# A change to a kernel

A Trainium2 kernel in Tile. Each change is traced through the code before it is run; then its result is given, and at the end why.

## The inputs

From the reference program:

~~~python
kernel_name = 'mk_seq_postln_d4_jaxref_r8_ac17f0'
~~~

The reference program's inputs, by name, type and shape:

~~~text
L0_attn_x: float32 [8, 256, 128]
L0_attn_ig_w: float32 [8, 16, 16]
L0_attn_ig_b: float32 [8, 16]
L0_attn_ag_w: float32 [8, 16, 16]
L0_attn_ag_b: float32 [8, 16]
L0_attn_a_param: float32 [128]
L0_ffn_wqkv: float32 [2, 128, 1536]
L0_ffn_q_scale: float32 [2, 64]
L0_ffn_k_scale: float32 [2, 64]
L0_ffn_wo: float32 [2, 512, 128]
L0_ffn_ln_g: float32 [2, 128]
L0_ffn_ln_b: float32 [2, 128]
L0_ffn_w1: float32 [2, 128, 682]
L0_ffn_b1: float32 [2, 682]
L0_ffn_w2: float32 [2, 341, 128]
L0_ffn_b2: float32 [2, 128]
L1_attn_W_in: float32 [128, 512]
L1_attn_conv_w: float32 [256, 1, 4]
L1_attn_conv_b: float32 [256]
L1_attn_W_xproj: float32 [256, 33]
L1_attn_w_dt: float32 [256]
L1_attn_b_dt: float32 [256]
L1_attn_A_log: float32 [256, 16]
L1_attn_D_param: float32 [256]
L1_attn_W_out: float32 [256, 128]
L1_ffn_w_router: float32 [128, 32]
L1_ffn_w_gate: float32 [32, 128, 128]
L1_ffn_w_up: float32 [32, 128, 128]
L1_ffn_w_down: float32 [32, 128, 128]
L2_attn_la_wqs: float32 [16, 128, 64]
L2_attn_la_wks: float32 [16, 128, 64]
L2_attn_la_wvs: float32 [16, 128, 64]
L2_attn_la_pw: float32 [1024, 128]
L2_attn_la_pb: float32 [128]
L2_attn_la_g: float32 [128]
L2_attn_la_b: float32 [128]
L2_attn_lf_w1: float32 [128, 512]
L2_attn_lf_b1: float32 [512]
L2_attn_lf_w2: float32 [512, 128]
L2_attn_lf_b2: float32 [128]
L2_attn_lf_g: float32 [128]
L2_attn_lf_b: float32 [128]
L2_attn_sa_wqs: float32 [16, 128, 64]
L2_attn_sa_wks: float32 [16, 128, 64]
L2_attn_sa_wvs: float32 [16, 128, 64]
L2_attn_sa_pw: float32 [1024, 128]
L2_attn_sa_pb: float32 [128]
L2_attn_sa_g: float32 [128]
L2_attn_sa_b: float32 [128]
L2_attn_pf_w1: float32 [128, 512]
L2_attn_pf_b1: float32 [512]
L2_attn_pf_w2: float32 [512, 128]
L2_attn_pf_b2: float32 [128]
L2_attn_pf_g: float32 [128]
L2_attn_pf_b: float32 [128]
L2_ffn_router_w: float32 [8, 128]
L2_ffn_rg: float32 [8, 128, 512]
L2_ffn_ru: float32 [8, 128, 512]
L2_ffn_rd: float32 [8, 512, 128]
L2_ffn_sg: float32 [128, 1024]
L2_ffn_su: float32 [128, 1024]
L2_ffn_sd: float32 [1024, 128]
L3_attn_w_qkv: float32 [128, 384]
L3_attn_w_o: float32 [128, 128]
L3_attn_log_xi: float32 [16]
L3_ffn_weight: float32 [128, 128]
L3_ffn_alpha: float32 [1]
L3_ffn_bias: float32 [128]
~~~

## The kernel

This version passes the check below. Parts that the changes do not touch are left out, as marked.

~~~python
from collections import deque
from contextlib import ExitStack, contextmanager
from itertools import chain
import numpy as np
import concourse.bass as bass
import concourse.tile as tile
from concourse import mybir
from concourse.masks import make_identity
from concourse._compat import with_exitstack
F32 = mybir.dt.float32
BF = mybir.dt.bfloat16
I32 = mybir.dt.int32
# ... lines 13 to 15 left out
PSUM = bass.MemoryType.PSUM
DRAM = bass.MemoryType.DRAM
P = 128
B = 8
S = 256
T = B * S
NT = T // P
EPS = 1e-5
NEG = -1.0e30
_V = {}
def _vcols():
    n = 0
    def add(name, k=1):
# ... lines 29 to 54 left out
    add("bias")
# ... lines 56 to 59 left out
def _tables():
    f = np.float32
    cols, n = [], 0
    def add(name, a):
        nonlocal n
        a = np.asarray(a, f)
        _C[name] = (n, n + a.shape[1])
        n += a.shape[1]
        cols.append(a)
# ... lines 69 to 79 left out
    tiles = lambda a: a.reshape(2, P, 64).transpose(1, 0, 2).reshape(P, P)
# ... lines 81 to 83 left out
    c3, s3 = np.cos(th), np.sin(th)
    cc, ss = np.ones((P, S), f), np.zeros((P, S), f)
    for h in range(16):
        if (h % 4) >> 1 & 1:
            for m in range(4):
                for odd in range(2):
                    cc[8 * h + 2 * m + odd] = c3[:, m]
                    ss[8 * h + 2 * m + odd] = s3[:, m] if odd else -s3[:, m]
    add("c3", cc)
    add("s3", ss)
# ... lines 94 to 101 left out
    def madd(name, a):
        nonlocal m
        a = np.asarray(a, f)
        _M[name] = (m, m + a.shape[1])
        m += a.shape[1]
        mcols.append(a)
# ... lines 108 to 118 left out
def _layout(d):
    d = {k: np.asarray(v) for k, v in d.items()}
    f = np.float32
    out = {}
    out["x"] = d["L0_attn_x"].reshape(T, P).T
    vec = np.zeros((P, _V["n"]), f)
    def put(name, a):
        a = np.asarray(a).reshape(-1)
# ... lines 127 to 139 left out
    put("convw", d["L1_attn_conv_w"].reshape(2, P, 4).transpose(0, 2, 1))
# ... lines 141 to 144 left out
    put("alog", d["L1_attn_A_log"].reshape(2, P, 16).transpose(0, 2, 1))
# ... lines 146 to 151 left out
    for r in range(3):
        vec[r::64, _V["lxi"] : _V["lxi"] + 4] = d["L3_attn_log_xi"].reshape(2, 8)[:, 1::2]
    put("alpha", np.repeat(d["L3_ffn_alpha"], P))
    put("bias", d["L3_ffn_bias"])
# ... lines 156 to 158 left out
    for h in range(8):
        r = slice(16 * h, 16 * h + 16)
        wg[r, 0, r] = d["L0_attn_ig_w"][h]
        wg[r, 1, r] = d["L0_attn_ag_w"][h]
    out["wg"] = wg.reshape(P, 2 * P)
    def chunks(w):
# ... lines 165 to 167 left out
        return a.reshape(k, P, -1).transpose(1, 0, 2).reshape(P, -1)
    scales = [d["L0_ffn_" + n] for n in ("q_scale", "k_scale")]
    out["qks"] = np.stack([a for s in scales for a in (s, np.roll(s, 32, 1))], 1).reshape(1, 512)
# ... lines 171 to 176 left out
    out["w1"] = np.concatenate(
        [d["L1_attn_W_in"], chunks(d["L1_attn_W_xproj"]), chunks(d["L1_attn_W_out"]), d["L1_ffn_w_router"], d["L2_ffn_router_w"].T], 1
    )
    for n in ("gate", "up", "down"):
        out[f"e1{n}"] = d[f"L1_ffn_w_{n}"]
    lay, ffn = [], []
    for a, m in (("la", "lf"), ("sa", "pf")):
        for n in ("wqs", "wks", "wvs"):
            lay.append(chunks(d[f"L2_attn_{a}_{n}"].transpose(0, 2, 1).reshape(1024, P)))
        lay.append(chunks(d[f"L2_attn_{a}_pw"]))
        ffn += [d[f"L2_attn_{m}_w1"], chunks(d[f"L2_attn_{m}_w2"])]
# ... lines 188 to 193 stand in the diff
    w = d["L3_attn_w_qkv"]
    pairs = w[:, :256].reshape(P, -1, 2)[:, :, ::-1].reshape(P, 256)
    out["w3"] = np.concatenate([w, pairs, d["L3_attn_w_o"], d["L3_ffn_weight"].T], 1)
    return {k: np.ascontiguousarray(v) for k, v in out.items()}
def interleave(gens, depth, lag, follow=None, follow_lag=0.0, extra=()):
    gens, live, t0 = list(gens), [], 0.0
    waiting, free, second = deque(), 0.0, [[0.0, g] for g in extra]
    while gens or live or second or waiting:
        while gens and len(live) < depth:
            live.append([t0, gens.pop(0)])
            t0 += lag
        while waiting and len(second) < 2:
            t, value = waiting.popleft()
            second.append([max(t, free), follow(value)])
# ... lines 208 to 211 left out
        except StopIteration as end:
# ... lines 213 to 217 left out
            if follow:
                waiting.append((t0, end.value))
def on_pe(gens, depth, extra=()):
    gens, live, free = list(gens), [[0.0, g] for g in extra], 0.0
    depth += len(live)
    while gens or live:
        while gens and len(live) < depth:
            live.append([free, gens.pop(0)])
# ... lines 226 to 234 left out
class _Kernel:
    def __init__(self, ctx, tc, ins, out):
        self.tc, self.nc, self.ins, self.out = tc, tc.nc, ins, out
# ... lines 238 to 240 left out
        self.right = lambda name, scope=ctx, bufs=1: scope.enter_context(
            tc.tile_pool(reuse_waits="tile", name=name, bufs=bufs, side="right")
# ... lines 243 to 245 left out
        self.dram = pool("dram", space=DRAM)
# ... lines 247 to 250 left out
        n = ins["w0"].shape[1] // 2
        self.w0 = self.right("w0", self.scope).tile([P, 2, n], F32, name="w_local")
        self.x = self.xs.tile([P, T], F32, tag="x", name="x_in")
        nc.sync.dma_start(self.x, ins["x"])
# ... lines 255 to 257 left out
        self.one = const.tile([P, 1], F32, name="one")
        nc.gpsimd.memset(self.one, 1.0)
        self.wg = const.tile([P, 2, P], F32, name="wg")
        nc.sync.dma_start(self.wg, ins["wg"].rearrange("p (a b) -> p a b", a=2))
        self.vec = const.tile([P, _V["n"]], F32, name="vec")
        nc.sync.dma_start(self.vec, ins["vec"])
        self.rot = const.tile([P, 512], F32, name="rot_table")
        nc.sync.dma_start(self.rot, ins["cst"][:, slice(*_C["rot"])])
        r = slice(_C["iota32"][0], _C["n"])
        self.rt = const.tile([P, r.stop - r.start], F32, name="route_tables")
        nc.sync.dma_start(self.rt, ins["cst"][:, r])
        self.msk = const.tile([P, _M["n"]], BF, name="msk")
        nc.gpsimd.dma_start(self.msk, ins["msk"])
        self.ident = const.tile([P, P], F32, name="ident")
        make_identity(nc, self.ident)
        self.centre = const.tile([P, P], F32, name="centre")
        nc.vector.tensor_scalar(self.centre, self.ident, -1.0 / P, None, ALU.add)
        self.identb = const.tile([P, P], BF, name="identb")
        nc.vector.tensor_copy(self.identb, self.ident)
# ... lines 277 to 287 left out
        self.gate2 = const.tile([P, 2, NT], F32, name="gate2")
# ... lines 289 to 291 left out
        for l in range(2):
            nc.sync.dma_start(self.w0[:, l, :], ins["w0"][:, l * n : (l + 1) * n])
        self.w1 = const.tile([P, ins["w1"].shape[1]], F32, name="w1")
        nc.sync.dma_start(self.w1, ins["w1"])
        self.places = [self.dram.tile([2560, P], F32, name=f"places{i}") for i in range(2)]
        self.scatters = [], []
    def v(self, name, j=0, n=1):
        c = _V[name] + j
        return self.vec[:, c : c + n]
# ... lines 301 to 308 left out
    def banks(self, **tags):
        with self.tc.tile_pool(reuse_waits="tile", name="ps", bufs=1, space=PSUM) as self.ps:
            self.tags = tags
            yield
    def psum(self, tag="M", name="ps", n=512):
        return self.ps.tile([P, n], F32, tag=tag, name=name, bufs=self.tags[tag])
    def mm(self, out, lhsT, rhs, start=True, stop=True):
        return self.nc.tensor.matmul(out, lhsT, rhs, start=start, stop=stop)
    def issue_after(self, later, earlier):
        for i in later:
            self.tc.add_manual_dep(
                i.ins,
                earlier.ins.name,
                mybir.DependencyInfo(mybir.DependencyClass.NoSync, mybir.DependencyReason.DATA),
                reason="issue order",
            )
    def wait_for(self, later, earlier):
        self.tc.add_manual_dep(
            later.ins,
            earlier.ins.name,
            mybir.DependencyInfo(mybir.DependencyClass.Sync, mybir.DependencyReason.DATA),
            reason="rows of one tensor",
        )
    def exp_ln(self, last=None):
        i = self.nc.scalar.preload_act_table_set("natural_log_exp_and_others")
        if last is not None:
            self.issue_after([i], last)
        self.tc.keep_in_program_order(i)
        return i
    def layernorm(self, *args, **kw):
        for _ in self.layernorm_steps(*args, **kw):
            pass
    def layernorm_steps(self, pool, src, dst, eps=EPS, tag="ln", steps=False):
        nc = self.nc
        n = src.shape[-1]
        if not steps and n <= S:
            ps = self.psum(name="ln")
            xc, var = ps[:, 0:n], ps[:, S : S + n]
            self.mm(xc, self.centre, src)
            sq = pool.tile([P, n], F32, tag=tag + "sq", name="ln_sq", bufs=2)
            nc.scalar.activation(sq, xc, AF.Square)
            self.mm(var, self.mean, sq)
            rs = pool.tile([P, n], F32, tag=tag + "rs", name="ln_rs", bufs=2)
            nc.scalar.activation(rs, var, AF.Ln, bias=eps)
            nc.scalar.activation(rs, rs, AF.Exp, scale=-0.5)
            nc.vector.tensor_mul(dst, xc, rs)
            return
        mean = self.psum(name="ln_mean")[:, :n]
        self.mm(mean, self.mean, src)
        xc = pool.tile([P, n], F32, tag=tag + "xc", name="ln_xc")
        nc.vector.tensor_sub(xc, src, mean)
        sq = pool.tile([P, n], F32, tag=tag + "sq", name="ln_sq")
        nc.scalar.activation(sq, xc, AF.Square)
        yield
        var = self.psum(name="ln_var")[:, :n]
        self.mm(var, self.mean, sq)
        rs = pool.tile([P, n], F32, tag=tag + "rs", name="ln_rs")
        nc.scalar.activation(rs, var, AF.Ln, bias=eps)
# ... lines 367 to 372 stand in the diff
        nc.vector.tensor_reduce(nm, sc, AX.X, ALU.max, negate=True)
        e = work.tile([P, groups, keys], F32, tag=tag, name="e")
        sm = small.tile([P, groups], F32, tag="sm", name="sm")
        for g in range(groups):
            nc.scalar.activation(e[:, g, :], sc[:, g, :], AF.Exp, bias=nm[:, g : g + 1], accum_out=sm[:, g : g + 1])
        rc = small.tile([P, groups], F32, tag="rc", name="rc")
        nc.vector.reciprocal(rc, sm)
        return e, rc
    def transposed(self, work, src, tag="pt"):
        pt = self.psum("B", "pt")
        for j in range(4):
            self.last = self.nc.tensor.transpose(pt[:, j * P : (j + 1) * P], src[:, j * P : (j + 1) * P], self.ident)
# ... lines 385 to 387 left out
    def rglru(self):
        nc, tc = self.nc, self.tc
        self.y = self.xs.tile([P, T], F32, tag="x", name="x_rglru")
        with tc.tile_pool(reuse_waits="tile", name="l0", bufs=1) as w, tc.tile_pool(reuse_waits="tile", name="l0t", bufs=2) as wk:
# ... lines 392 to 396 left out
            self.cleared = [
                nc.sync.dma_start(p.rearrange("(p g a) d -> p g (a d)", g=5, p=P), zero.unsqueeze(1).to_broadcast([P, 5, 512]))
# ... lines 399 to 403 left out
    def rglru_group(self, b0, tiles, work):
        nc = self.nc
        cols = slice(b0 * S, (b0 + 4) * S)
# ... lines 407 to 409 left out
        gx, ga, sh, pp = tiles
        flat = lambda a: a.rearrange("p b s -> p (b s)")
        nc.gpsimd.memset(sh[:, :, 0:1], 1.0)
        for i in range(2):
            bs = slice(2 * i, 2 * i + 2)
            for k, (dst, bias) in enumerate(((gx, "igb"), (ga, "agb"))):
                ps = self.psum("M", "gate")
                self.mm(ps, self.wg[:, k, :], flat(x[:, bs]))
                last = nc.scalar.activation(flat(dst[:, bs]), ps, AF.Sigmoid, bias=self.v(bias))
# ... lines 419 to 421 left out
        nc.scalar.activation(sh[:, :, 1:S], ga[:, :, 0 : S - 1], AF.Exp, scale=c1)
        nc.scalar.activation(ga, ga, AF.Exp, scale=c2)
        for b in range(4):
            nc.vector.tensor_tensor_scan(pp[:, b], sh[:, b], self.zero.to_broadcast([P, S]), 1.0, ALU.mult, ALU.add)
# ... lines 426 to 428 left out
        nc.scalar.activation(ga, ga, AF.Ln)
        nc.scalar.activation(ga, ga, AF.Exp, scale=0.5)
# ... lines 431 to 435 left out
        for b in range(4):
            nc.vector.tensor_tensor_scan(ga[:, b], self.one.to_broadcast([P, S]), gx[:, b], 0.0, ALU.mult, ALU.add)
# ... lines 438 to 443 left out
    def softplus(self, pool, src, n, tag, scale=1.0, bias=0.0):
        nc = self.nc
        e = pool.tile([P, n], F32, tag=tag + "e", name="sp_e")
        nc.scalar.activation(e, src, AF.Abs, scale=scale, bias=bias)
        nc.scalar.activation(e, e, AF.Exp, scale=-1.0)
        l = pool.tile([P, n], F32, tag=tag + "l", name="sp_l")
        nc.scalar.activation(l, e, AF.Ln, bias=1.0)
# ... lines 451 to 454 left out
        nc.scalar.activation(t, src, AF.Relu, scale=scale, bias=bias)
        nc.vector.tensor_add(l, l, t)
        return l
    def shift(self, dst, src):
        nc = self.nc
        nc.gpsimd.tensor_copy(dst[0:64, :], src[0:64, :])
        nc.gpsimd.memset(dst[64:P, 0:1], 0.0)
        nc.scalar.copy(dst[64:P, 1:S], src[64:P, 0 : S - 1])
    def local_qk(self, l, h, w, rot, work, local, small, pools):
        nc = self.nc
        ss = small.tile([P, 4, 8], F32, tag="ss", name="ss")
        rn = small.tile([P, 4, 8], F32, tag="rn", name="rn")
        ts = []
        for n in range(2):
            for t in range(2):
# ... lines 470 to 473 left out
                nc.vector.tensor_reduce(ss[:, 2 * n + t, :], sq, AX.X, ALU.add)
                t1 = local.tile([P, 8, 64], F32, tag="t1", name="t1", bufs=3)
                t2 = local.tile([P, 8, 2, 32], F32, tag="t2", name="t2", bufs=3)
                table = lambda k: rot[:, l, 2 * n + k, t, :].unsqueeze(1).to_broadcast([P, 8, 64])
# ... lines 478 to 480 left out
                ts.append((t1, t2.rearrange("p h a d -> p h (a d)")))
                yield 2.0
            r = slice(2 * n, 2 * n + 2)
            nc.gpsimd.tensor_scalar(ss[:, r], ss[:, r], 1e-24, None, ALU.max)
            nc.scalar.activation(rn[:, r], ss[:, r], AF.Ln, scale=65536.0)
            nc.scalar.activation(rn[:, r], rn[:, r], AF.Exp, scale=-0.5)
            dst = pools.tile([P, 4, S], F32, tag="qk"[n], name="qk"[n])
            for t in range(2):
                t1, t2 = ts.pop(0)
# ... lines 490 to 492 left out
                if n:
                    nc.gpsimd.tensor_tensor(t1, t1, rn[:, 2 + t, :].unsqueeze(2).to_broadcast([P, 8, 64]), ALU.mult)
                for c in range(4):
                    cols = slice(c * P, (c + 1) * P)
                    nc.tensor.transpose(ps[:, cols], f1[:, cols], self.ident)
                nc.scalar.copy(dst[:, :, t * P : (t + 1) * P], ps.rearrange("p (c t) -> p c t", c=4))
            if n:
                k = dst
            else:
                q = dst
            yield 1.5
        return q, k, rn
    def local_attention(self, l, h, w, rot, work, local, small, pools):
        nc = self.nc
        q, k, rn = yield from self.local_qk(l, h, w, rot, work, local, small, pools)
        v = pools.tile([P, 3, 512], F32, tag="v", name="v")
        for a in range(3):
            ps = self.psum("Q", "vps")
            self.mm(ps, h[:, 64 * a : 64 * a + P], w[:, l, 1024:1536])
            nc.scalar.copy(v[:, a, :], ps)
        yield 1.5
        ot = pools.tile([P, 4, S], F32, tag="ot", name="ot")
        parts = (((0, P, 0, 0),), ((128, 64, 64, 1), (192, 64, 128, 2)))
        for t in range(2):
            mask = self.m("band")[:, t * P : (t + 1) * P].unsqueeze(1).to_broadcast([P, 4, P])
# ... lines 518 to 520 left out
            for g in range(4):
                for q0, n, k0, _ in parts[t]:
                    for j in range(2):
                        r = slice(64 * j, 64 * j + 64)
# ... lines 525 to 532 left out
            for j in range(2):
                for g in range(4):
                    nc.scalar.activation(
                        e[:, j, g, :], scs[:, j, g, :], AF.Exp, bias=nm[:, j, g : g + 1], scale=rq[:, j, g : g + 1], accum_out=sm[:, j, g : g + 1]
# ... lines 537 to 539 left out
            nc.gpsimd.tensor_tensor(e, e, rc.unsqueeze(3).to_broadcast([P, 2, 4, P]), ALU.mult)
            yield 4.0
            pts = [self.transposed(local, e[:, j].rearrange("p g k -> p (g k)")) for j in range(2)]
            o = self.psum("M", "o").rearrange("p (c t) -> p c t", c=4)
            for g in range(4):
                for q0, n, _, a in parts[t]:
                    qs = slice(q0 - t * P, q0 - t * P + n)
# ... lines 547 to 549 left out
            nc.scalar.copy(ot[:, :, t * P : (t + 1) * P], o)
            yield 3.0
        return ot
    def local_block(self, l, x, w, rot, work, local, small, pools):
        nc = self.nc
        wo = w[:, l, 1536:2048].rearrange("p (c f) -> p c f", c=4)
# ... lines 556 to 560 left out
        ot = yield from self.local_attention(l, h, w, rot, work, local, small, pools)
        ps = self.psum("M", "wo")
        for c in range(4):
            self.mm(ps[:, 0:S], wo[:, c, :], ot[:, c, :], c == 0, c == 3)
# ... lines 565 to 573 left out
        gs = [self.psum("M", "g") for _ in range(2)]
# ... lines 575 to 577 left out
        with self.tc.high_priority():
            for c in range(3):
                last = nc.scalar.activation(ge[0 : size(c), c, :], part(c), AF.Gelu, bias=self.v(f"b1g{l}", c)[0 : size(c), :])
# ... lines 581 to 584 left out
        ps = self.psum("M", "a")
# ... lines 586 to 591 left out
        ps = self.psum("M", "w2")
# ... lines 593 to 599 left out
    def mamba_sequence(self, b, x, y, na, das, work, scan):
# ... lines 601 to 604 left out
        flat = lambda a: a.rearrange("p c s -> p (c s)")
        tile = lambda name, bufs=1: work.tile([P, 2, S], F32, tag="ma_" + name, name=name, bufs=bufs)
        ps = self.psum("M", "xin").rearrange("p (c s) -> p c s", c=2)
# ... lines 608 to 610 left out
        for c in range(2):
            nc.scalar.activation(xc[:, c, :], ps[:, c, :], AF.Identity, scale=self.v("convw", 4 * c + 3), bias=self.v("convb", c))
# ... lines 613 to 617 left out
        ps = self.psum("M", "z")
# ... lines 619 to 621 left out
        nc.scalar.activation(flat(sz), ps, AF.Silu)
        self.exp_ln(nc.scalar.activation(xc, xc, AF.Silu))
        yield 2.0
        ps = self.psum("M", "xps")
# ... lines 626 to 628 left out
        nc.scalar.copy(xs, ps[0:33, 0:S])
        xd = self.dram.tile([33, S], F32, name=f"xs{b}")
        nc.sync.dma_start(xd, xs)
        def rows(m):
            bc = scan.tile([P, 2, 2, S], F32, tag="bc", name="bc", bufs=3)
            for k in range(2):
                r = 1 + 16 * k + 2 * m
                src = xd[r : r + 2, :].rearrange("n s -> (n s)").unsqueeze(0).to_broadcast([P, 2 * S])
                nc.sync.dma_start(bc[:, k].rearrange("p n s -> p (n s)"), src)
            return bc
        raw = self.psum("M", "raw")[:, 0:S]
        self.mm(raw, self.ident[0:33, 0:1].to_broadcast([33, P]), xs)
# ... lines 641 to 645 left out
        nc.scalar.activation(e, e, AF.Exp, scale=-1.0)
        nc.scalar.activation(d, e, AF.Ln, bias=1.0)
# ... lines 648 to 677 left out
        ps = self.psum("M", "wout")[:, 0:S]
# ... lines 679 to 690 left out
        ps = self.psum("M", "lg")[:, 0 : 2 * n]
# ... lines 692 to 694 left out
    def local_mamba(self):
        nc, tc = self.nc, self.tc
        w = self.w0
        with (
            tc.tile_pool(reuse_waits="tile", name="ma1", bufs=1) as one,
            tc.tile_pool(reuse_waits="tile", name="ma", bufs=2) as work,
            tc.tile_pool(reuse_waits="tile", name="mas", bufs=6) as small,
            tc.tile_pool(reuse_waits="tile", name="map", bufs=2) as scan,
        ):
# ... lines 704 to 735 left out
            tiles.append(scan.tile([P, 4, S], F32, tag="bc", name="rg", bufs=3))
# ... lines 737 to 746 left out
            def then(value):
# ... lines 748 to 752 left out
                steps = self.mamba_sequence(b, z, self.x, na, das, work, scan)
# ... lines 754 to 805 left out
    def route1(self, t0, t1, pools, small):
# ... lines 807 to 829 left out
        rows = self.y_next.rearrange("p (t d) -> p t d", d=P)
# ... lines 831 to 865 left out
    def route2(self, b, z, work, small):
        nc = self.nc
        E, CAP = 8, 320
        ts = slice(2 * b, 2 * b + 2)
# ... lines 870 to 872 left out
        rs = four[:, 6, 0]
        nc.scalar.activation(rs, self.ssq[:, ts], AF.Ln, scale=1.0 / P, bias=float(np.finfo(np.float32).eps))
        nc.scalar.activation(rs, rs, AF.Exp, scale=-0.5)
# ... lines 876 to 939 left out
    def rows_of(self, pool, k):
        nc = self.nc
        bt = pool.tile([P, 2560], F32, name="bt")
        got = [pool.tile([P, 4, P], F32, name=f"got{g}") for g in range(5)]
# ... lines 944 to 953 left out
    def gather(self, pool, buf, get, t, tag, bufs=None):
        r = pool.tile([P, P], F32, tag=tag, name="got", **({"bufs": bufs} if bufs else {}))
# ... lines 956 to 962 left out
    def weights1(self, pool, g):
        w = pool.tile([P, 3, 4, P], F32, tag="w", name="w_moe1")
        for k, n in enumerate(("gate", "up", "down")):
            self.nc.sync.dma_start(w[:, k], self.ins[f"e1{n}"][4 * g : 4 * g + 4].rearrange("e h f -> h e f"))
        return w
    def moe1(self):
        nc, tc = self.nc, self.tc
        E, CAP = 32, 80
        with (
            tc.tile_pool(reuse_waits="tile", name="m1", bufs=1) as one,
            tc.tile_pool(reuse_waits="tile", name="m1w", bufs=3) as work,
        ):
            full = one.tile([96, 4 * P], F32, name="bias_full")
            nc.sync.dma_start(full, self.ins["b2"])
            bt, group = self.rows_of(one, 0)
            self.cst = self.fw.tile([P, _C["iota32"][0] - 512], F32, name="cst")
            nc.sync.dma_start(self.cst, self.ins["cst"][:, 512 : _C["iota32"][0]])
            self.w3 = self.fw.tile([P, self.ins["w3"].shape[1]], F32, name="w3")
            nc.sync.dma_start(self.w3, self.ins["w3"])
            groups = 0
            ybuf = self.ybuf1 = self.dram.tile([E * CAP, P], F32, name="ybuf1")
            yv = ybuf.rearrange("(e c) d -> c e d", c=CAP)
            for g in range(E // 4):
# ... lines 986 to 989 left out
                if g == 2:
                    self.bias_rows(one, full)
                pg, pu = self.psum("A", "pg"), self.psum("A", "pu")
                for k, pp in enumerate((pg, pu)):
# ... lines 994 to 997 left out
                nc.scalar.activation(sg, pg[:, : 4 * CAP], AF.Silu)
# ... lines 999 to 1007 left out
    def raw_weights(self, pool, i):
        w = pool.tile([P, 2048], F32, tag="w", name="w_attn")
        self.nc.sync.dma_start(w, self.ins["w2"][:, 2048 * i : 2048 * (i + 1)])
        return w
    def fold(self, name, pool, then=None):
# ... lines 1013 to 1017 left out
        for which in range(2):
            if which:
                if then:
                    self.raw.append(then())
# ... lines 1022 to 1024 left out
            for r in range(2):
                banks = self.psum("A", "fold", 1024).rearrange("p (j f) -> p j f", j=2)
                for c in range(4):
                    for j in range(2):
                        rows = slice(64 * j, 64 * j + 64)
                        self.mm(banks[:, j, c * P : (c + 1) * P], lhs[rows, 4 * r + c, :], rhs[rows, 4 * r + c, :])
                for j in range(2):
# ... lines 1032 to 1034 left out
                    else:
                        nc.scalar.copy(vp[:, :, g, :], banks[:, j].rearrange("p (a b) -> p a b", a=4))
                yield
        ps = self.psum("B", "less")
# ... lines 1039 to 1041 left out
        nc.vector.tensor_sub(res, self.ident, ps[:, :P])
        return kq, vp, res
    def bias_rows(self, pool, full):
        nc = self.nc
        self.bias = self.fc.tile([96, 4, P], BF, name="bias_rows")
        flat = self.bias.rearrange("p i d -> p (i d)")
        part = pool.tile([96, 4 * P], BF, name="bias_part")
        for i in range(3):
            r = slice(32 * i, 32 * i + 32)
            self.issue_after([nc.vector.tensor_copy(part, full)], self.placed)
            self.issue_after([nc.gpsimd.tensor_copy(flat[r], part[r])], self.scatters[0][-1])
            if i < 2:
                nc.vector.tensor_sub(full, full, part)
    def add_bias(self, out, i):
        self.mm(out[:, 0:2, :], self.onesb[0:96, :], self.bias[:, i : i + 1, :].to_broadcast([96, 2, P]), True, False)
    def normed(self, ps, work, small, tag):
        nc = self.nc
        st = small.tile([P, 2, 6], F32, tag="st", name="st")
        mv = small.tile([P, 2, 2], F32, tag="mv", name="mv")
        for t in range(2):
            nc.vector.bn_stats(st[:, t, :], ps[:, t, :])
            nc.vector.bn_aggr(mv[:, t, :], st[:, t, :])
        rs = small.tile([P, 2], F32, tag="rs", name="rs")
        nc.scalar.activation(rs, mv[:, :, 1], AF.Ln, bias=EPS)
        nc.scalar.activation(rs, rs, AF.Exp, scale=-0.5)
        z = work.tile([P, 2, P], F32, tag=tag, name="z")
        for t in range(2):
            nc.vector.tensor_scalar(z[:, t, :], ps[:, t, :], mv[:, t, 0:1], rs[:, t : t + 1], ALU.subtract, ALU.mult)
        return z
    def by_channel(self, z):
        zt = self.psum("B", "zt")
        for t in range(2):
            self.nc.tensor.transpose(zt[:, t * P : (t + 1) * P], z[:, t, :], self.ident)
        return zt[:, :S]
    def mha(self, x, fw, mask, bias, work, small, pools):
# ... lines 1077 to 1079 left out
        for g in range(4):
            k = pools.tile([P, 4, S], F32, tag="kp", name="kp", bufs=8)
            for i in range(2):
# ... lines 1083 to 1085 left out
                nc.scalar.copy(k[:, 2 * i : 2 * i + 2, :].rearrange("p a b -> p (a b)"), ps)
            kp.append(k)
            yield 1.8, 0.0
        cols = [[slice(P * t + 32 * c, P * t + 32 * c + 32) for c in range(4)] for t in range(2)]
        rows = [slice(32 * c, 32 * c + 32) for c in range(4)]
        es = []
        for t in range(2):
            sc = self.psum("A", "sc")
            sc3 = sc.rearrange("p (h k) -> p h k", h=16)
            if mask is not None:
                for c in range(4):
                    self.mm(sc3[rows[c]], self.identb[:, rows[c]], mask.unsqueeze(1).to_broadcast([P, 16, 32]), True, False)
            for g in range(4):
                for c in range(4):
                    first = mask is None and g == 0
                    self.mm(sc3[rows[c], 4 * g : 4 * g + 4, :], x[:, cols[t][c]], kp[g][:, :, cols[t][c]], first, g == 3)
# ... lines 1102 to 1104 left out
            nc.vector.tensor_tensor(e, sc3, nm.unsqueeze(2).to_broadcast([P, 16, 32]), ALU.subtract)
            nc.scalar.activation(e, e, AF.Exp)
# ... lines 1107 to 1110 left out
            nc.gpsimd.tensor_tensor(e, e, rc.unsqueeze(2).to_broadcast([P, 16, 32]), ALU.mult)
            es.append(e)
            yield 1.3, 0.0
        vs = []
        for t in range(2):
            v = pools.tile([P, 4, 4, P], F32, tag="vs", name="vs", bufs=3)
            for c in range(4):
                ps = self.psum("K", "vps")
                for j in range(4):
                    self.mm(ps[rows[j], :], x[:, cols[t][c]], vp[:, j, :, :])
                copy = nc.scalar.copy if c % 2 else nc.vector.tensor_copy
                copy(v[:, c, :, :].rearrange("p a b -> p (a b)"), ps)
            vs.append(v)
            yield 3.6, 0.5
        out = self.psum("M", "out").rearrange("p (t d) -> p t d", t=4)
        self.add_bias(out, bias)
        for t in range(2):
            pt = self.transposed(work, es[t].rearrange("p g k -> p (g k)"))
            for g in range(4):
                for c in range(4):
                    self.mm(out[rows[c], t, :], pt[:, g, rows[c]], vs[t][:, c, g, :], False, False)
            for c in range(4):
                self.mm(out[rows[c], t, :], x[:, cols[t][c]], res, False, t == 1)
# ... lines 1134 to 1136 left out
    def ffn(self, x, w, name, bias, work, small):
# ... lines 1138 to 1141 left out
        for i in range(2):
            ps = self.psum("K", "hps")
            for j in range(2):
                c = 2 * i + j
                self.mm(ps[:, j * S : (j + 1) * S], w1[:, c * P : (c + 1) * P], x)
                nc.scalar.activation(h[:, c, :], ps[:, j * S : (j + 1) * S], AF.Relu, bias=self.v(name + "_b1", c))
        yield 1.8, 1.0
        out = self.psum("M", "out").rearrange("p (t d) -> p t d", t=4)
        self.add_bias(out, bias)
        for t in range(2):
            ts = slice(t * P, (t + 1) * P)
            for c in range(4):
                self.mm(out[:, t, :], h[:, c, ts], w2[:, c, :], False, False)
            self.mm(out[:, t, :], x[:, ts], self.ident, False, t == 1)
# ... lines 1156 to 1158 left out
    def chunked(self):
# ... lines 1160 to 1164 left out
        there = lambda src, dst: (cp(src), pc(dst))
        with (
            tc.tile_pool(reuse_waits="tile", name="ch", bufs=3) as work,
            tc.tile_pool(reuse_waits="tile", name="chs", bufs=6) as small,
            tc.tile_pool(reuse_waits="tile", name="chp", bufs=2) as pools,
            tc.tile_pool(reuse_waits="tile", name="prep", bufs=1) as prep,
        ):
            def affine(z, name, tag, view=None):
                zt = self.by_channel(z)
                x = work.tile([P, S], F32, tag=tag, name="x_" + name)
                src, dst = view(zt, x) if view else (zt, x)
                nc.vector.tensor_scalar(dst, src, self.v(name + "_g"), self.v(name + "_b"), ALU.mult, ALU.add)
                return x
            got = []
            def results(b):
                got.extend(self.gather(work, self.ybuf1, self.get1, 2 * b + j, "got", 6) for j in range(2))
            for b in range(3):
                results(b)
            def combined(b):
                ps = self.psum("B", "back")
                for j in range(2):
                    t = 2 * b + j
                    r = got[t]
                    nc.vector.tensor_scalar(r, r, self.gate1[:, t : t + 1], None, ALU.mult)
                    nc.tensor.transpose(ps[:, j * P : (j + 1) * P], r, self.ident)
                if b + 3 < B:
                    assert len(got) == 2 * b + 6
                    results(b + 3)
                s = work.tile([P, S], F32, tag="xc", name="xc", bufs=1)
                self.combined = nc.vector.scalar_tensor_tensor(s, self.x[:, bass.ts(b, S)], 2.0, ps[:, 0:S], ALU.mult, ALU.add)
# ... lines 1195 to 1200 left out
            def one_sequence(b):
                cs = bass.ts(b, S)
                if b not in ready:
                    yield 0.0, 6.0 * b
                    ready[b] = yield from combined(b)
                xb = ready.pop(b)
                z = yield from self.mha(xb, self.fws[0], None, 0, work, small, pools)
                if b == B - 1:
                    self.weights_shared()
                nc.scalar.activation(xb, xb, AF.Identity, bias=self.v("pf_b"))
                x1 = affine(z, "la", "x1")
                yield 0.3, 0.6
                z = yield from self.ffn(x1, w[:, 0, :], "lf", 1, work, small)
                x2 = affine(z, "lf", "x2", there)
                yield 0.3, 0.6
                z = yield from self.mha(x2, self.fws[1], self.m("blk8"), 2, work, small, pools)
                x3 = affine(z, "sa", "x1")
                yield 0.3, 0.6
                if b + 3 < B:
                    ready[b + 3] = yield from combined(b + 3)
                z = yield from self.ffn(x3, w[:, 1, :], "pf", 3, work, small)
                zt = self.by_channel(z)
                x4 = work.tile([P, S], F32, tag="x2", name="x_pf")
                nc.vector.scalar_tensor_tensor(cp(x4), pc(zt), self.v("pf_g"), cp(xb), ALU.mult, ALU.add)
                yield 0.3, 0.6
                out = self.psum("M", "out").rearrange("p (t d) -> p t d", t=4)
                for t in range(2):
                    nc.tensor.transpose(out[:, t, :], x4[:, t * P : (t + 1) * P], self.ident)
                z = self.normed(out[:, 0:2, :], work, small, "z")
                yield 0.3, 2.5
                for t in range(2):
                    sq = work.tile([P, P], F32, tag="xsq", name="xsq", bufs=1)
                    nc.scalar.activation(sq, z[:, t, :], AF.Square, accum_out=self.ssq[:, 2 * b + t : 2 * b + t + 1])
# ... lines 1234 to 1239 stand in the diff
                yield 0.3, 1.0
                if b < B - 1:
                    yield from self.rest
# ... lines 1243 to 1248 stand in the diff
    def weights2(self, e):
        nc = self.nc
        w = self.wmoe.tile([P, 3, 512], F32, tag="w", name="w_moe2")
        nc.sync.dma_start(w[:, 0, :], self.ins["e2rg"][e])
        nc.sync.dma_start(w[:, 1, :], self.ins["e2ru"][e])
        nc.sync.dma_start(w[:, 2, :].rearrange("p (c h) -> p c h", c=4), self.ins["e2rd"][e].rearrange("(c p) h -> p c h", p=P))
        return w
    def weights_shared(self):
        nc = self.nc
        gu = self.fw.tile([P, 2, 1024], F32, tag="la_kq", name="w_shared")
        nc.sync.dma_start(gu[:, 0, :], self.ins["e2sg"])
        nc.sync.dma_start(gu[:, 1, :], self.ins["e2su"])
        down = self.fw.tile([P, 1024], F32, tag="la_vp", name="w_shared")
        nc.sync.dma_start(down.rearrange("p (c h) -> p c h", c=8), self.ins["e2sd"].rearrange("(c p) h -> p c h", p=P))
        self.wsh = gu, down
    def moe2(self):
# ... lines 1265 to 1267 left out
        y = self.xs.tile([P, T], F32, tag="x", name="x_moe2")
        ws = self.ws
        gu, down = self.wsh
        keep = self.pool("keep")
        self.typed_start()
        with (
            tc.tile_pool(reuse_waits="tile", name="m2", bufs=1) as one,
            tc.tile_pool(reuse_waits="tile", name="m2w", bufs=2) as work,
        ):
            ss = []
# ... lines 1278 to 1299 stand in the diff
                next(common)
            for _ in self.rest:
                pass
            bt, group = self.rows_of(one, 1)
            for _ in common:
                pass
            ybuf = self.dram.tile([E * CAP, P], F32, name="ybuf2")
            groups = 0
            for e in range(E):
                w = ws.pop(0) if ws else self.weights2(e)
                while 512 * groups < CAP * (e + 1):
# ... lines 1311 to 1314 left out
                for c in range(4):
                    pg, pu = self.psum("A", "pg"), self.psum("A", "pu")
                    self.mm(pg[:, :CAP], w[:, 0, c * P : (c + 1) * P], xe)
                    self.mm(pu[:, :CAP], w[:, 1, c * P : (c + 1) * P], xe)
                    nc.scalar.activation(h[:, c, :], pg[:, :CAP], AF.Silu)
                    nc.vector.tensor_mul(h[:, c, :], h[:, c, :], pu[:, :CAP])
                ys = work.tile([P, 3, P], F32, tag="ys", name="ys")
                py = self.psum(name="py")
                for i, n in enumerate((P, P, CAP - 2 * P)):
                    for c in range(4):
                        self.mm(py[0:n, i * P : (i + 1) * P], h[:, c, i * P : i * P + n], w[:, 2, c * P : (c + 1) * P], c == 0, c == 3)
                nc.any.tensor_copy(ys[:, 0:2, :].rearrange("p a b -> p (a b)"), py[:, 0 : 2 * P])
                nc.any.tensor_copy(ys[0:64, 2, :], py[0:64, 2 * P : 3 * P])
                r0 = e * CAP
                nc.sync.dma_start(ybuf[r0 : r0 + 2 * P, :].rearrange("(a p) d -> p a d", p=P), ys[:, 0:2, :])
# ... lines 1330 to 1350 stand in the diff
            first = chain(results(0, self.ty), self.typed_before(0))
            for i in (2, 3):
                for _ in shared(i):
                    next(first, None)
            for _ in first:
                pass
            self.exp_ln(self.silu)
    def ternary_weights(self, pool, out):
        nc = self.nc
        wt = self.w3[:, 768:896]
        ab = pool.tile([P, 1], F32, name="ab")
        nc.vector.tensor_reduce(ab, wt, AX.X, ALU.add, apply_absolute_value=True)
        ps = self.psum()
# ... lines 1364 to 1370 left out
        we = out.tile([P, P], F32, name="we")
        nc.vector.tensor_scalar(we, wt, th, self.v("alpha"), ALU.is_gt, ALU.mult)
        nc.vector.tensor_sub(we, we, lo)
        return we
    def typed_weights(self, pool):
# ... lines 1376 to 1378 left out
        self.we = self.ternary_weights(pool, self.fw)
        ix = pool.tile([P, 4], F32, name="ix")
        i = nc.scalar.activation(ix, self.v("lxi", 0, 4), AF.Exp, scale=-1.0)
        self.issue_after([i], self.exp_ln_load)
        self.decay = self.fw.tile([P, 4, S], BF, name="decay")
        rows = self.c("row3")
        for h in range(2):
            decay = self.decay[:, 2 * h : 2 * h + 2, :]
            full = self.rot.rearrange("p (i s) -> p i s", i=2)
            for i in range(2):
                i = nc.vector.tensor_scalar(full[:, i, :], self.c("place"), ix[:, 2 * h + i : 2 * h + i + 1], None, ALU.mult)
                self.issue_after([i], self.combined)
            part = pool.tile([P, 2, S], BF, tag="part", name="decay_part")
            for i in range(3):
# ... lines 1393 to 1395 left out
                if i == 0:
                    nc.vector.tensor_scalar(decay, part, rows[:, 0:1], None, ALU.mult)
                else:
                    nc.vector.scalar_tensor_tensor(decay, part, rows[:, i : i + 1], decay, ALU.mult, ALU.add)
    def typed_inputs(self, xb, vm, work):
        nc = self.nc
        rot = []
        for n in range(2):
            ps = self.psum("M", "proj")
            self.mm(ps[:, 0:S], self.w3[:, n * P : (n + 1) * P], xb)
            self.mm(ps[:, S:512], self.w3[:, 384 + n * P : 384 + (n + 1) * P], xb)
# ... lines 1407 to 1409 left out
            nc.vector.tensor_mul(t2, ps[:, S:512], self.c("s3"))
            nc.gpsimd.tensor_add(t1, t1, t2)
            rot.append(t1)
# ... lines 1413 to 1415 left out
        for i in (0, 4):
            shp = [P, 4, S]
            nc.gpsimd.tensor_tensor(
                km[:, i : i + 4, :], k.unsqueeze(1).to_broadcast(shp), self.c("sel8")[:, i : i + 4].unsqueeze(2).to_broadcast(shp), ALU.mult
            )
        yield
        ps = self.psum("M", "v")
        for t in range(2):
            self.mm(ps[:, t * P : (t + 1) * P], xb[:, t * P : (t + 1) * P], self.w3[:, 256:384])
# ... lines 1425 to 1430 left out
    def typed_scores(self, unit, q, km, decay, last):
        t, r0, r1 = unit
        keys, nr = P * (t + 1), r1 - r0
        sc = self.psum("A", "sc", 1024).rearrange("p (j r k) -> p j r k", j=2, r=nr)
        half = [slice(64 * j, 64 * j + 64) for j in range(2)]
        line = [self.mm(sc[:, j], q[h, t * P : (t + 1) * P], km[h, r0:r1, 0:keys], True, False) for j, h in enumerate(half)]
        for j, h in enumerate(half):
            line.append(self.mm(sc[:, j, 1::2, :], self.onesb[h, :], decay[h, r0 // 2 : r1 // 2, 0:keys], False, False))
        for j in range(2):
            line.append(self.mm(sc[:, j, :, keys - P : keys], self.identb, self.m("causal").unsqueeze(1).to_broadcast([P, nr, P]), False, True))
        for i in line:
            if last is not None:
                self.issue_after([i], last)
            last = i
        return sc, last
    def typed_softmax(self, unit, sc, work, small):
        nc = self.nc
        t, r0, r1 = unit
        keys, n = P * (t + 1), 2 * (r1 - r0)
# ... lines 1450 to 1454 left out
        for i in reversed(range(n)):
            nc.scalar.activation(e[:, i, :], sc[:, i, :], AF.Exp, bias=nm[:, i : i + 1], accum_out=sm[:, i : i + 1])
        rc = small.tile([P, n], F32, tag="rc", name="rc")
        self.paced = nc.vector.reciprocal(rc, sm)
        nc.gpsimd.tensor_tensor(e, e, rc.unsqueeze(2).to_broadcast([P, n, keys]), ALU.mult)
# ... lines 1460 to 1463 left out
    def typed_outputs(self, unit, pts, vm, o, last):
        t, r0, r1 = unit
        for i in range(4):
            r, kt = r0 + i // (t + 1), i % (t + 1)
            for j, pt in enumerate(pts):
                m = self.mm(
                    o[64 * j : 64 * j + 64, t * P : (t + 1) * P],
                    vm[:, kt, r * P + 64 * j : r * P + 64 * j + 64],
                    pt[:, i, :],
                    r == 0 and kt == 0,
                    r == 7 and kt == t,
                )
                if last is not None:
                    self.issue_after([m], last)
    def typed_start(self):
        one, self.ty, self.tys = self.pool("ty1"), self.pool("ty", 2), self.pool("tys", 6)
        self.vms, self.inputs = [], {}
        for i in range(2):
# ... lines 1482 to 1487 stand in the diff
        nc, work, small = self.nc, self.ty, self.tys
        we, decay, inputs, before = self.we, self.decay, self.inputs, self.typed_before
        def after(b, o):
            cs = bass.ts(b, S)
# ... lines 1492 to 1510 stand in the diff
        scs, es, o = {}, {}, None
        for i in range(n + 3):
            last = pts = None
            if i >= 3:
                pts = self.typed_transposed(es.pop(i - 3), work)
                last = self.last
            if i < n:
                b, u = units[i]
                while b not in inputs:
                    if next(side[0], True):
# ... lines 1521 to 1527 left out
            if i >= 3:
                b, u = units[i - 3]
                if u[:2] == (0, 0):
                    o = self.psum("O", "o")[:, 0:S]
                    if b + 2 < B:
                        side.append(self.results(b + 2, work))
                self.typed_outputs(u, pts, inputs[b][2], o, last)
                if u[:2] == (1, 6):
                    rest = after(b, o)
                    next(rest)
                    if b + 2 < B:
                        side.append(before(b + 2))
                    side.append(rest)
# ... lines 1541 to 1545 left out
BANKS = {"local_mamba": dict(Q=2, A=1, B=1, M=2, Y=1), "chunked": dict(K=3, A=2, B=1, M=2), "moe2": dict(A=2, B=2, M=3, S=1), "typed": dict(A=2, B=2, O=1, M=1)}
STAGES = ("rglru", "local_mamba", "moe1", "chunked", "moe2", "typed")
@with_exitstack
def kernel_body(ctx: ExitStack, tc: tile.TileContext, ins, out, stages=STAGES):
    k = _Kernel(ctx, tc, ins, out)
    for s in stages:
        with k.banks(**BANKS.get(s, dict(A=2, B=2, M=4))):
            getattr(k, s)()
def kernel(**inputs):
    import concourse.bacc as _bacc
    from concourse.bass_utils import run_bass_kernel_spmd as _run
    nc = _bacc.Bacc("TRN2", target_bir_lowering=False, num_devices=1)
    arrays = {f"in_{n}_dram": a for n, a in _layout(inputs).items()}
    ins = {
        n[3:-5]: nc.dram_tensor(n, a.shape, mybir.dt.from_np(a.dtype), kind="ExternalInput").ap() for n, a in arrays.items()
    }
    out = nc.dram_tensor("out_0_dram", (P, T), F32, kind="ExternalOutput").ap()
    with tile.TileContext(nc) as tc:
        kernel_body(tc, ins, out)
    r = _run(nc, [arrays], core_ids=[0])
    return np.ascontiguousarray(np.asarray(r.results[0]["out_0_dram"]).T).reshape(B, S, P)
~~~

## The check

Each version is built for the chip and then run in the instruction-level simulator with its race detector on. The run must end, and the outputs must be finite and agree with the reference within bounds. A version can fail by a data race, a semaphore race, a deadlock, NaN or inf, wrong values, a read of memory that it has not written, or a refusal by the build. The simulator fills memory that was never written with NaN and refuses most reads of bytes that still belong to an earlier tile. Tile gives a tile its slot at its first write; tiles of one tag take their slots in the order in which the code first writes them, while other ready work may be reordered; a deadlock over slots is found when the kernel is built. The race detector takes semaphore waits and drains, with what follows from them, as order. Queue order serves between TensorE's matmuls and transposes, except in the row-tile case below; on another engine it does not order a compute instruction's write after an earlier compute instruction's read, whatever the distance. It also counts as data races, when nothing orders them, two engines on one PSUM bank and 32-partition quadrant, reads included; two matmuls from different row tiles of one tiling mode into one bank and quadrant; and two Pool instructions in which different Q7 cores both read or both write the same 16 partitions, the cores being counted from each operand's start partition. A wait on an engine's compute instruction covers its earlier compute instructions. Most reads of SBUF or PSUM bytes last written under another tensor's name are refused, padding included.

## Change 1, to the kernel above

~~~diff
--- before.py
+++ after.py
@@ -188,6 +188,7 @@
     rows = np.zeros((96, 4, P), f)
     rows[::32] = np.stack([d["L2_attn_" + n] for n in ("la_pb", "lf_b2", "sa_pb", "pf_b2")])
     out["b2"] = rows.reshape(96, 4 * P)
+    out["rows"] = np.asarray(d["L3_ffn_bias"], f).reshape(1, P)
     out["w2"], out["wf"] = np.concatenate(lay, 1), np.concatenate(ffn, 1)
     for n in ("rg", "ru", "rd", "sg", "su", "sd"):
         out["e2" + n] = d["L2_ffn_" + n]
@@ -367,6 +368,24 @@
         self.norm = nc.scalar.activation(rs, rs, AF.Exp, scale=-0.5)
         yield
         nc.vector.tensor_mul(dst, xc, rs)
+    def token_norm(self, src, dst, small):
+        nc = self.nc
+        st = small.tile([P, 2, 6], F32, tag="st", name="st")
+        mv = small.tile([P, 2, 2], F32, tag="mv", name="mv")
+        for t in range(2):
+            nc.vector.bn_stats(st[:, t, :], src[:, t, :])
+            nc.vector.bn_aggr(mv[:, t, :], st[:, t, :])
+        rs = small.tile([P, 2], F32, tag="rs", name="rs")
+        nc.scalar.activation(rs, mv[:, :, 1], AF.Ln, bias=EPS)
+        self.norm = nc.scalar.activation(rs, rs, AF.Exp, scale=-0.5)
+        yield
+        for t in range(2):
+            nc.vector.tensor_scalar(dst[:, t, :], src[:, t, :], mv[:, t, 0:1], rs[:, t : t + 1], ALU.subtract, ALU.mult)
+    def channels(self, z, dst, copy):
+        ps = self.psum("M", "zt")
+        for t in range(2):
+            self.nc.tensor.transpose(ps[:, t * P : (t + 1) * P], z[:, t, :], self.ident)
+        copy(dst, ps[:, 0:S])
     def softmax(self, small, work, sc, groups, keys, tag):
         nc = self.nc
         nm = small.tile([P, groups], F32, tag="nm", name="nm")
@@ -1234,6 +1253,7 @@
                 nc.any.tensor_copy(y[:, cs], self.by_channel(z))
                 yield 0.3, 0.8
                 self.logits(b, y, self.w1[:, 866:874], self.lg2[:, 2 * b : 2 * b + 2, :])
+                nc.sync.dma_start(self.zrows[b * S : (b + 1) * S, :].rearrange("(t p) d -> p t d", p=P), z)
                 assert self.routed == b
                 self.routed = b + 1
                 self.rest = self.route2(b, z, work, small)
@@ -1243,6 +1263,7 @@
                 else:
                     next(self.rest)
             self.routed = 0
+            self.zrows = self.dram.tile([T, P], F32, name="rows_chunked")
             on_pe([one_sequence(b) for b in range(B)], 3, [self.typed_weights(prep)])
         self.chunk_scope.close()
         self.x = y
@@ -1278,22 +1299,25 @@
             def shared(i):
                 cs = bass.ts(i, 512)
                 acc = self.psum("S", "acc")
+                s = keep.tile([P, 4, P], F32, name=f"s{i}")
+                nc.sync.dma_start(s, self.zrows[512 * i : 512 * (i + 1), :].rearrange("(t p) d -> p t d", p=P))
+                ss.append(s)
                 for c in range(8):
                     pg, pu = self.psum("A", "pg"), self.psum("A", "pu")
                     self.mm(pg, gu[:, 0, c * P : (c + 1) * P], x[:, cs])
                     self.mm(pu, gu[:, 1, c * P : (c + 1) * P], x[:, cs])
                     h = work.tile([P, 512], F32, tag="sh", name="sh")
-                    i = nc.scalar.activation(h, pg, AF.Silu)
+                    self.silu = nc.scalar.activation(h, pg, AF.Silu)
                     if self.norm:
-                        self.issue_after([i], self.norm)
+                        self.issue_after([self.silu], self.norm)
                         self.norm = None
-                    self.silu = i
                     self.paced = nc.vector.tensor_mul(h, h, pu)
-                    self.mm(acc, down[:, c * P : (c + 1) * P], h, c == 0, c == 7)
+                    for t in range(4):
+                        ts = slice(t * P, (t + 1) * P)
+                        self.mm(acc[:, ts], h[:, ts], down[:, c * P : (c + 1) * P], c == 0 and t == 0, c == 7 and t == 3)
                     yield
-                s = keep.tile([P, 512], F32, name=f"s{i}")
-                nc.vector.tensor_add(s, acc, x[:, cs])
-                ss.append(s)
+                s = s.rearrange("p t d -> p (t d)")
+                nc.vector.tensor_add(s, acc, s)
             self.norm = None
             common = shared(0)
             for _ in range(2):
@@ -1330,21 +1354,20 @@
                 nc.sync.dma_start(ybuf[r0 + 2 * P : r0 + CAP, :], ys[0:64, 2, :])
             got = [[self.gather(keep, ybuf, self.get2[:, k], t, f"got{k}{t}") for k in range(2)] for t in range(NT)]
             def results(b, work):
-                ps = self.psum("M", "back")
+                z = self.rows(b)
                 for j in range(2):
                     t = 2 * b + j
-                    r1, r2 = got[t]
-                    i = nc.vector.tensor_scalar(r1, r1, self.gate2[:, 0, t : t + 1], None, ALU.mult)
-                    self.issue_after([i], self.paced)
-                    nc.vector.scalar_tensor_tensor(r1, r2, self.gate2[:, 1, t : t + 1], r1, ALU.mult, ALU.add)
-                    nc.tensor.transpose(ps[:, j * P : (j + 1) * P], r1, self.ident)
-                s = work.tile([P, S], F32, tag="s", name="s")
-                nc.vector.tensor_add(s, ss[b // 2][:, b % 2 * S : (b % 2 + 1) * S], ps[:, 0:S])
+                    for k in range(2):
+                        i = nc.vector.scalar_tensor_tensor(z[:, j, :], got[t][k], self.gate2[:, k, t : t + 1], z[:, j, :], ALU.mult, ALU.add)
+                        if k == 0:
+                            self.issue_after([i], self.paced)
                 yield
                 if b == 0:
                     self.exp_ln(self.silu)
-                yield from self.layernorm_steps(work, s, y[:, bass.ts(b, S)], steps=True)
+                yield from self.token_norm(z, z, self.tys)
+                self.channels(z, y[:, bass.ts(b, S)], nc.vector.tensor_copy)
             self.results = results
+            self.rows = lambda b: ss[b // 2][:, b % 2 * 2 : b % 2 * 2 + 2, :]
             for _ in shared(1):
                 pass
             self.x = y
@@ -1482,6 +1505,8 @@
             vm = one.tile([P, 2, 8 * 136], F32, name=f"vm{i}")
             self.nc.gpsimd.memset(vm, 0.0)
             self.vms.append(vm)
+        self.bias3 = one.tile([P, P], F32, name="bias3")
+        self.nc.sync.dma_start(self.bias3, self.ins["rows"].to_broadcast([P, P]))
     def typed_before(self, b):
         self.inputs[b] = yield from self.typed_inputs(self.x[:, bass.ts(b, S)], self.vms[b % 2], self.ty)
     def typed(self):
@@ -1492,19 +1517,31 @@
             ot = work.tile([P, S], F32, tag="ot", name="ot")
             nc.scalar.copy(ot, o)
             yield
-            ps = self.psum("M", "wo")
-            self.mm(ps[:, 0:S], self.w3[:, 640:768], ot)
-            s = work.tile([P, S], F32, tag="s", name="s")
-            nc.vector.tensor_add(s, ps[:, 0:S], self.x[:, cs])
+            ps = self.psum("M", "wo")[:, 0:S]
+            for t in range(2):
+                ts = slice(t * P, (t + 1) * P)
+                self.mm(ps[:, ts], ot[:, ts], self.w3[:, 640:768], t == 0, t == 1)
+            s = work.tile([P, 2, P], F32, tag="s", name="s")
+            flat = lambda a: a.rearrange("p t d -> p (t d)")
+            nc.vector.tensor_add(flat(s), ps, flat(self.rows(b)))
             yield
-            yield from self.layernorm_steps(work, s, s, steps=True)
-            ps = self.psum("M", "lin")
-            self.mm(ps[:, 0:S], we, s)
-            s2 = work.tile([P, S], F32, tag="s2", name="s2")
-            nc.vector.scalar_tensor_tensor(s2, ps[:, 0:S], self.v("bias"), s, ALU.add, ALU.add)
+            yield from self.token_norm(s, s, small)
+            st = work.tile([P, S], F32, tag="st", name="s_t")
+            self.channels(s, st, nc.scalar.copy)
+            nc.gpsimd.tensor_tensor(s, s, self.bias3.unsqueeze(1).to_broadcast([P, 2, P]), ALU.add)
             yield
-            yield from self.layernorm_steps(work, s2, s2, steps=True)
-            nc.sync.dma_start(self.out[:, cs], s2)
+            ps = self.psum("M", "lin")[:, 0:S]
+            for t in range(2):
+                ts = slice(t * P, (t + 1) * P)
+                self.mm(ps[:, ts], st[:, ts], we, t == 0, t == 1)
+            s2 = work.tile([P, 2, P], F32, tag="s2", name="s2")
+            nc.vector.tensor_add(flat(s2), ps, flat(s))
+            yield
+            yield from self.token_norm(s2, s2, small)
+            s3 = work.tile([P, S], F32, tag="s3", name="s3")
+            self.channels(s2, s3, nc.scalar.copy)
+            yield
+            nc.sync.dma_start(self.out[:, cs], s3)
         units = [(b, u) for b in range(B) for u in [(0, 0, 4), (0, 4, 8)] + [(1, r, r + 2) for r in range(0, 8, 2)]]
         n = len(units)
         side = deque([chain(self.results(1, work), before(1))])
~~~

### Trace

**Step 1. The hunks in order.**
- `_layout`: new input `rows`, `[1, 128]`, from `L3_ffn_bias`.
- New `token_norm`: tags `st`, `mv`, `rs`; DVE statistics, ACT Ln/Exp, DVE scaling. New `channels`: PSUM tag `M`, two PE transposes, one copy.
- `chunked`: DRAM tile `zrows` `[2048, 128]`, and one SP store of `z` per sequence.
- `shared`: `s{i}` becomes `[P, 4, P]` and is loaded from `zrows` first. The down projection becomes four matmuls per chunk into `acc` (tag `S`).
- `results`: works in place on rows of `ss`, then norm, transpose and copy to `y`. `self.rows` is added.
- `typed_start`: `bias3` `[P, P]` by a broadcast DMA.
- `after`: output projection and linear layer in token form, new tags `st` and `s3`, a Pool bias add, and the output stored from `s3`.

**Step 2. Does `zrows` hold the residual that `x[:, cs]` held?** In `one_sequence`, `nc.any.tensor_copy(y[:, cs], self.by_channel(z))` puts `z[:, t, :]` transposed into columns 128t onward. The store writes `z[p, t, d]` to row 256b+128t+p, column d. For b=0, t=1, p=5, that is row 133, and `y` holds the same token in column 133. For b=7, t=1, p=127 it is row 2047, the last of 2048. The store is traced before `self.route2(b, z, work, small)`, so any rewrite of `z` in the left-out body is a later write, which Tile makes wait for the DMA. `self.zrows` is assigned before `on_pe` runs any generator. Rows and meaning agree.

**Step 3. Is the read-back ordered and complete?** `shared(i)` reads rows 512i to 512i+511 as `(t p) d -> p t d`. i=0 takes b=0 and b=1; i=3 takes rows 1536 to 2047, b=6 and b=7. All eight stores are traced inside `on_pe`, before `moe2`. The DMA notes say that one queue does not order two DMAs, so the load needs the stores' completion. Both name one Tile DRAM tile, whose read-after-write dependency becomes a semaphore wait. Every byte loaded was stored under that name.

**Step 4. Does the earlier first write of `s{i}` disturb slots?** Its tile names are s0 to s3 in the one-buffer `keep` pool, 2048 bytes each as before. The visible `vm{i}` tiles in another one-buffer pool stay live together by distinct names, and these do the same. s0 is now written before `for _ in self.rest: pass`. Whether its bytes overlap something that `self.rest` still reads depends on `route2`, which is left out. The printed lines show no overlap. The load's data comes from traced stores, and the printed lines show no cycle through it.

**Step 5. Accumulation in `acc`.** `h` is `[hidden, 512 tokens]`, and `down` chunk c is `[hidden, d]`. `h[:, ts].T @ down` is `[token, d]`, which matches `s[:, t, :]`. At c=0, t=0, start is true and clears the bits of the 2 KiB bank over all quadrants. At c=0, t=1..3, start is false with clear bits on disjoint columns, so they overwrite. For c=1..7 every column has its bit set and adds. The Trainium skill's PSUM page gives exactly this form: `first_mm` only on the first matmul in the bank. The last, c=7, t=3, carries stop. `acc` is the only tile in its slot, and no start falls between. The sum is sound.

**Step 6. The `i` and `s` names.** Previously `i` was rebound to an instruction; now it stays the index, so `name=f"s{i}"` is clean. `ss.append(s)` stores the 3-D tile before `s = s.rearrange(...)`. The final add has one PSUM input and one SBUF input, with an in-place output at identical addresses. `ss[2]` is appended only when `shared(2)` starts, after `shared(1)`, so the order is 0, 1, 2, 3.

**Step 7. `results` values.** `b % 2 * 2` gives 0 or 2, so b=0 takes slots 0:2 of s0, b=3 takes 2:4 of s1, and b=7 takes 2:4 of s3. Per j, k=0 adds gate·got and k=1 adds the other. The old code summed the same three terms. Row p of `got` is token p of tile t, since it used to be transposed into the same columns. `token_norm` gives (z−mean)·(var+EPS)^−0.5 over 128 features, as the old norm did without affine terms. `bn_stats` and `bn_aggr` use the shapes of `normed`. The transposes fill columns 0:256 before the copy to `y`, so no unwritten PSUM is read.

**Step 8. Could the manual edges make a cycle?** `issue_after([i], self.paced)` places a DVE instruction behind an already traced DVE one. In `moe2`, results(0) runs during `shared(2)`, when `paced` and `silu` exist. `exp_ln(self.silu)` precedes Ln and Exp; `self.norm` is then the Exp, and the next Silu follows it. That Exp depends on `ss[0]`, finished with `common`, and on gathers, not on the coming Silu. Every edge points backwards in trace order, so these edges alone make no cycle here.

**Step 9. The single `M` bank in `typed`.** Every block in `after` and `channels` allocates, fills and evacuates between two yields: wo then add, zt then copy, lin then add. No generator parks with `M` unread in the changed code. PE transposes wait for DVE scaling, which waits for ACT; neither needs a later `M` tile. `after` has seven yields before and after the change. `results` loses one, which the consuming `next(side[0], True)` tolerates.

**Step 10. Algebra of `after`.** The old product was `w_o.T @ ot`; now it is `ot[:, ts].T @ w_o`, its transpose. At t=0 start clears the bank, and t=1 overwrites its own 128 columns. The residual `self.rows(b)` must be normalised already: b=0 was drained in `moe2`, b=1 is the first side item, and b+2 is queued ahead of `before(b + 2)`, whose result the later units need. The linear product is `st.T @ we`, again the transpose. `st` is made from `s` before the Pool add of the bias, so the bias stays out of the linear input; Tile orders that write after the transposes that read `s`. The final transpose restores `[d, token]` for `out[:, cs]`.

**Step 11. Operand legality and `bias3`.** The Pool add has three SBUF operands, and all start at partition 0, so core k always touches its own 16 partitions. `in_rows_dram` sliced `[3:-5]` is `rows`; its `[1, 128]` broadcast fills all partitions, with bias along d. ACT and DVE copies out of PSUM are legal, and all data is fp32.

**Step 12. Space.** In `ty`, three norm tags of 1 KiB by 2 no longer arise and `st` and `s3` by 2 arrive: 6 KiB against 4 KiB. `bias3` adds 512 bytes and `tys` adds under 1 KiB. Growth is not positive. PSUM tags and counts are unchanged.

**Step 13. Weighing.** No printed line gives a fault. The riskiest new access is the load of `s{i}` from `zrows`, closed by `nc.sync.dma_start(self.zrows[b * S : (b + 1) * S, :]...)` into the same tracked tile for all eight b. The remaining doubt is the earlier claim of s0 while `self.rest` is open. The forecast is a pass.

Verdict before the run: it passes the check (chance of passing: 86 in 100).

### Result

The version passed the check. It also gave the right result on a Trainium2 chip.

## Why change 1 passed

A near version deadlocked:

~~~text
DeadlockException: Deadlock detected!
Tile s_12123 (needed by I-12124, InstDMACopy from kernel.py::1303) is waiting for a slot of tag 's' (without tag= or offset=, a tile's tag is its name) of pool 'keep' (bufs=1); all of that tag's slots are held by s_11464.
Tile acc_12214 (needed by I-12224, InstMatmult from kernel.py::317) is waiting for a slot of tag 'S' of pool 'ps' (bufs=1); all of that tag's slots are held by acc_12122.
Tile sh_12257 (needed by I-12258, InstActivation from kernel.py::1310) is waiting for a slot of tag 'sh' (without tag= or offset=, a tile's tag is its name) of pool 'm2w' (bufs=2); all of that tag's slots are held by sh_12221, sh_12236.
[cut]
~~~

From that version to this one:

~~~diff
--- before.py
+++ after.py
@@ -1300,5 +1300,5 @@
                 cs = bass.ts(i, 512)
                 acc = self.psum("S", "acc")
-                s = keep.tile([P, 4, P], F32, name="s")
+                s = keep.tile([P, 4, P], F32, name=f"s{i}")
                 nc.sync.dma_start(s, self.zrows[512 * i : 512 * (i + 1), :].rearrange("(t p) d -> p t d", p=P))
                 ss.append(s)
~~~

The easiest place to break is the lifetime of the four residual tiles. Each `shared(i)` allocates one from `keep`, loads it, appends it to `ss` and finishes with `nc.vector.tensor_add(s, acc, s)`. The readers come much later: `results(b, work)` updates `self.rows(b)` in place, and `after` reads it once more in `nc.vector.tensor_add(flat(s), ps, flat(self.rows(b)))`. All four tiles must therefore be live together.

A tile's default tag is its name, as the message says. `name=f"s{i}"` gives s0 to s3, one slot each in the `bufs=1` pool. The name is formed at the head of `shared`, before the chunk loop, so `i` is still the index there; a rebinding inside the loop would come too late to change it.

With `name="s"` all share one slot. The message shows `s_12123` waiting while `s_11464` holds it. Likely `s_12123` belongs to `shared(1)`: its closing add cannot run, so `acc_12122` keeps the only `S` slot, `acc_12214` waits, and the matmuls that would read `sh_12221` and `sh_12236` cannot free those. `results(0)` follows `self.paced`, the first multiply of `shared(2)`, which does not itself need the missing `acc` slot, so that edge is not what blocks. The last reader of the first `s` comes in `typed`, whose PSUM pool is opened only after that of `moe2` has closed. The cut message does not print that last link.

The deciding rule is the message's tag and slot rule, applied to lifetimes in the code.

The trace in hindsight. The forecast was right. Step 4 decided it: "stay live together by distinct names" is the property the near version lacks, and step 6 is right that `i` stays the index, though the clean name does not need it: the allocation now stands before the loop in which `i` used to be rebound. The trace did not spell out the consequence of one shared name or follow the readers of `ss` into `typed` as a slot question; step 10 met that reader only for its values. The recount holds: seven yields in `after`, two left in `results`, row 133, and 6 KiB against 4 KiB. Step 4 rested on the left-out body of `route2` for the early claim of s0; the passing run settles that doubt for the check. The separate chip result was also right.

To carry over. When a tile without a `bufs=` of its own is allocated repeatedly in a `bufs=1` pool and kept in a list for later readers, check that each allocation gets its own tag or, without `tag=`, its own name, and that the index in the name is not rebound before the name is formed. Follow the last reader of the first tile past the allocation of the second.
